# A change to a kernel

A Trainium2 kernel in raw Bass. Each change is traced through the code before it is run; then its result is given, and at the end why.

## The kernel

This version passes the check below.

~~~python
from contextlib import ExitStack, nullcontext
import concourse.bass as bass
from concourse import mybir
ALU = mybir.AluOpType
ACT = mybir.ActivationFunctionType
F32 = mybir.dt.float32
U32 = mybir.dt.uint32
F32R = mybir.dt.float32r
P = 128
QUAD = 32
def dlrm_tower_kernel(nc, dense, ids, tables, W1, b1, W2, b2, W3, out):
    B, D = dense.shape
    F = ids.shape[1]
    NV = F + 1
    NT = B // P
    N1 = W1.shape[1]
    N2 = W2.shape[1]
    N1T, N2T = N1 // P, N2 // P
    ZC = 4
    DUP, ND = 4, 3
    ROWS = list(range(NV)) + list(range(DUP, DUP + ND))
    QUADS = [(10, 1, 23), (15, 11, 0), (19, 15, 6), (10, 7, 19)]
    GS = 4
    CH = 32
    NCH = P // CH
    BG = CH // GS // 2
    NPK = 6
    small = min(tb.shape[0] for tb in tables)
    picks = [v for v in range(1, NV) if tables[v - 1].shape[0] == small][-NPK:]
    R = 8
    ON_ACT = [1, 2, 2, 2, 2, 1]
    KP = small // R
    assert KP * R == small and small <= 2048 and KP <= P and B <= 512 and len(picks) == NPK == len(ON_ACT)
    TPG = 4
    gathered_vs = [v for v in range(NV) if v not in picks]
    GROUPS = [gathered_vs[n:n + TPG] for n in range(0, len(gathered_vs), TPG)]
    NG = len(GROUPS)
    GPE = NG // 2
    assert D == P and B % (2 * P) == 0 and N1T == 4 and N2T == 2 and NG == 6
    assert NCH == 4 and len(ROWS) <= QUAD and BG * GS * NV <= 512
    def runs(vs):
        out, n = [], 0
        while n < len(vs):
            m = n + 1
            while m < len(vs) and vs[m] == vs[m - 1] + 1:
                m += 1
            out.append((n, vs[n], m - n))
            n = m
        return out
    dense_t = dense.rearrange("(p t) d -> p t d", t=NT)
    ids_t = ids.bitcast(U32).rearrange("(p t) f -> p t f", t=NT)
    with ExitStack() as ctx:
        def sb(name, shape, dt=F32):
            return ctx.enter_context(nc.sbuf_tensor(name, shape, dt))
        def psum(name, shape):
            return ctx.enter_context(nc.psum_tensor(name, shape, F32))
        def sem(name):
            return ctx.enter_context(nc.semaphore(name))
        def two(name):
            return [sem(name + "0"), sem(name + "1")]
        ident = sb("ident", [P, P])
        idx = sb("idx", [P, 2, F], U32)
        vecs = sb("vecs", [P, 2, NV, D])
        vecsT = sb("vecsT", [P, 2, P, QUAD])
        denseT = sb("denseT", [P, 2, P])
        Z = sb("Z", [P, ZC, P])
        Wz = sb("Wz", [P, ZC, N1])
        Wda = sb("Wda", [P, N1])
        Wdb = sb("Wdb", [P, N1])
        Wd = sb("Wd", [P, N1])
        W2s = sb("W2s", [P, N1T, N2])
        NR = N1T + 2 * N2T
        rows = sb("rows", [NR, P])
        cols = sb("cols", [P, NR])
        h1 = sb("h1", [P, N1T, P])
        h2 = sb("h2", [P, N2T, P])
        y = sb("y", [1, P, NT])
        zeros = sb("zeros", [P, N1])
        ids_all = sb("ids_all", [P, NT, F], U32)
        idsf = sb("idsf", [P, NT, F])
        idsT = sb("idsT", [F, B], F32R)
        ident_r = sb("ident_r", [F, F], F32R)
        row_no = sb("row_no", [P, R])
        row_neg = sb("row_neg", [P, R])
        wanted = sb("wanted", [KP, NPK, B])
        table = sb("table", [KP, NPK, R, D])
        onehot = sb("onehot", [KP, 2, R, B], F32R)
        tab_hi = sb("tab_hi", [KP, NPK, R, D], F32R)
        tab_lo = sb("tab_lo", [KP, 2, R, D], F32R)
        picked = sb("picked", [P, NPK, B])
        gram = psum("gram", [P, 3, 2, 512])
        mlp = psum("mlp", [P, 2, 512])
        BUFFER = [0, 1, 2, 0]
        tp_bank = [gram[:, n // 2, n % 2, :] for n in (2, 3, 4, 5, 2, 3)]
        l2_acc = [mlp[:, 0, 0:P], gram[:, 0, 0, 0:P]]
        spread_ids = [gram[:, n // 2, n % 2, :] for n in range(NPK)]
        l3_acc = mlp[0:1, 1, 0:P]
        idx_loaded = two("idx_loaded")
        dense_loaded = two("dense_loaded")
        gathered = [[sem(f"gathered{s}_{g}") for g in range(NG)] for s in range(2)]
        ids_all_loaded = sem("ids_all_loaded")
        idsf_ready = sem("idsf_ready")
        idsT_full = sem("idsT_full")
        idsT_ready = sem("idsT_ready")
        row_no_ready = sem("row_no_ready")
        table_loaded = [sem(f"table_loaded{u}") for u in range(NPK)]
        hi_ready = sem("hi_ready")
        lo_ready = sem("lo_ready")
        ids_spread = sem("ids_spread")
        wanted_ready = sem("wanted_ready")
        apart_ready = sem("apart_ready")
        onehot_dve = sem("onehot_dve")
        onehot_act = sem("onehot_act")
        selected = sem("selected")
        picked_ready = sem("picked_ready")
        last_placed = sem("last_placed")
        ident_zero = sem("ident_zero")
        ident_ready = sem("ident_ready")
        zeros_ready = sem("zeros_ready")
        wz_zeroed = sem("wz_zeroed")
        pad_zeroed = sem("pad_zeroed")
        wz_loaded = sem("wz_loaded")
        wd_loaded = sem("wd_loaded")
        wd_ready = sem("wd_ready")
        w2_loaded = sem("w2_loaded")
        rows_loaded = sem("rows_loaded")
        cols_full = sem("cols_full")
        cols_ready = sem("cols_ready")
        tile_transposed = sem("tile_transposed")
        tp_full = two("tp_full")
        tp_copied = two("tp_copied")
        gram_full = sem("gram_full")
        lower_filled = two("lower_filled")
        gram_copied = two("gram_copied")
        l1_full = two("l1_full")
        h1_ready = two("h1_ready")
        l2_full = two("l2_full")
        h2_ready = two("h2_ready")
        l3_full = sem("l3_full")
        y_copied = sem("y_copied")
        y_stored = sem("y_stored")
        block = ctx.enter_context(nc.Block())
        def made(u, on_act):
            return sum(n if on_act else R - n for n in ON_ACT[:u])
        SETUP_GROUPS = [[], [0], [1], [2, 3], [4, 5], []]
        assert len(SETUP_GROUPS) == NPK and NPK <= 6
        def wz_parts():
            def column(k, p, g):
                rows, upper, lower = QUADS[k]
                return (upper if p < rows else lower) + g
            def run(x, y, k, p, g, dp, dg):
                n = 0
                while (y + n < NV and p < len(ROWS) and g < ZC
                       and (column(k, p, g), ROWS[p]) == ((x, y + n) if dp else (y + n, x))):
                    n, p, g = n + 1, p + dp, g + dg
                return n
            found = {}
            for x in range(NV - 1):
                y = x + 1
                while y < NV:
                    n, *place = max((run(x, y, k, p, g, dp, 1 - dp), k, p, g, dp) for k in range(4)
                                    for p in range(len(ROWS)) for g in range(ZC) for dp in (0, 1))
                    assert n, "a pair has no place"
                    found[x, y] = n, place
                    y += n
            parts, done = [], set()
            for (x, y), (n, (k, p, g, dp)) in found.items():
                if (x, y) in done:
                    continue
                row = D + x * (NV - 1) - x * (x - 1) // 2 + y - x - 1
                p0 = QUAD * k + p
                if dp:
                    parts.append((Wz[p0:p0 + n, g, :], W1[row:row + n, :]))
                elif found.get((x + 1, y)) == (n, [k, p + 1, g, 0]):
                    done.add((x + 1, y))
                    apart = NV - 2 - x
                    parts.append((Wz[p0:p0 + 2, g:g + n, :],
                                  W1[row:row + 2 * apart, :].rearrange("(o g) n -> o g n", o=2)[:, 0:n, :]))
                else:
                    parts.append((Wz[p0:p0 + 1, g:g + n, :],
                                  W1[row:row + n, :].rearrange("(o g) n -> o g n", o=1)))
            return parts
        def if_next(eng, i, s):
            return eng.If(i < NT // 2 - 1) if s else nullcontext()
        def after(i, s):
            return (i + 1, 0) if s else (i, 1)
        @block.sync
        def _(sp):
            def load_dense(t, s):
                sp.dma_start(vecs[:, s, 0, :], dense_t[:, t, :]).then_inc(dense_loaded[s], 16)
            def load_table(u):
                sp.dma_start(table[:, u], tables[picks[u] - 1].rearrange("(p r) d -> p r d", r=R)
                             ).then_inc(table_loaded[u], 16)
            sp.dma_start(ids_all[:], ids_t).then_inc(ids_all_loaded, 16)
            load_table(0)
            load_table(1)
            load_dense(0, 0)
            sp.dma_start(rows[0:N1T, :], b1.rearrange("(n p) -> n p", p=P)).then_inc(rows_loaded, 16)
            sp.dma_start(rows[N1T:N1T + N2T, :], b2.rearrange("(n p) -> n p", p=P)).then_inc(rows_loaded, 16)
            sp.dma_start(rows[N1T + N2T:NR, :], W3.rearrange("(n p) o -> n (p o)", p=P)).then_inc(rows_loaded, 16)
            for u in range(2, NPK):
                load_table(u)
            load_dense(1, 1)
            sp.dma_start(Wda[:], W1[0:D, :]).then_inc(wd_loaded, 16)
            sp.dma_start(Wdb[:], W1[W1.shape[0] - D:W1.shape[0], :]).then_inc(wd_loaded, 16)
            sp.wait_ge(wz_zeroed, 1)
            for dst, src in wz_parts():
                sp.dma_start(dst, src).then_inc(wz_loaded, 16)
            sp.dma_start(W2s[:], W2.rearrange("(k p) n -> p k n", p=P)).then_inc(w2_loaded, 16)
            with sp.Fori(1, NT // 2) as i:
                for s in range(2):
                    sp.wait_ge(tile_transposed, 2 * i + s - 1)
                    sp.dma_start(idx[:, s, :], ids_t[:, 2 * i + s, :]).then_inc(idx_loaded[s], 16)
                    load_dense(2 * i + s, s)
            sp.wait_ge(y_copied, NT)
            sp.dma_start(out.rearrange("b o -> o b"), y[:].rearrange("o p t -> o (p t)")).then_inc(y_stored, 16)
            sp.wait_ge(y_stored, 16)
        @block.gpsimd
        def _(pool):
            nc.gpsimd.memset(ident[:], 0.0).then_inc(ident_zero, 1)
            nc.gpsimd.iota(row_no[:], [[1, R]], base=0, channel_multiplier=R,
                           allow_small_or_imprecise_dtypes=True).then_inc(row_no_ready, 1)
            nc.gpsimd.iota(row_neg[:], [[-1, R]], base=0, channel_multiplier=-R,
                           allow_small_or_imprecise_dtypes=True).then_inc(row_no_ready, 1)
            pool.wait_ge(ident_zero, 1)
            nc.gpsimd.affine_select(out=ident[:], in_=ident[:], compare_op=ALU.not_equal, fill=1.0, base=0,
                                    pattern=[[-1, P]], channel_multiplier=1).then_inc(ident_ready, 1)
            def gather(s, ids_of_tile):
                for g, vs in enumerate(GROUPS):
                    for v in vs:
                        if v:
                            nc.gpsimd.indirect_dma_start(
                                vecs[:, s, v, :], None, tables[v - 1],
                                bass.IndirectOffsetOnAxis(ids_of_tile[:, v - 1:v], 0)).then_inc(gathered[s][g], 16)
            for s in range(2):
                pool.wait_ge(ids_all_loaded, 16)
                gather(s, ids_all[:, s, :])
            with pool.Fori(1, NT // 2) as i:
                for s in range(2):
                    pool.wait_ge(tile_transposed, 2 * i + s - 1)
                    pool.wait_ge(idx_loaded[s], 16 * i)
                    gather(s, idx[:, s, :])
        def copy_out(e, eng, copy, relu):
            def transposes(i, s, groups):
                for g in groups:
                    if g % 2 != e:
                        continue
                    eng.wait_ge(tp_full[e], GPE * (2 * i + s) + g // 2 + 1)
                    if g == 0:
                        copy(denseT[:, s, :], tp_bank[0][:, 0:P])
                    for n, v0, nv in runs(GROUPS[g]):
                        last = copy(vecsT[:, s, :, v0:v0 + nv],
                                    tp_bank[g][:, n * P:(n + nv) * P].rearrange("d (v b) -> d b v", v=nv))
                        lo, hi = max(v0, DUP), min(v0 + nv, DUP + ND)
                        if lo < hi:
                            last = copy(vecsT[:, s, :, NV + lo - DUP:NV + hi - DUP],
                                        tp_bank[g][:, (n + lo - v0) * P:(n + hi - v0) * P].rearrange(
                                            "d (v b) -> d b v", v=hi - lo))
                    last.then_inc(tp_copied[e], 1)
            def products(i, s):
                for ch in range(NCH):
                    eng.wait_ge(gram_full, NCH * (2 * i + s) + ch + 1)
                    def fill(j, k, rows, c0):
                        src = gram[QUAD * j:QUAD * j + rows, BUFFER[ch], :, 0:BG * GS * NV].rearrange(
                            "r a (q j c) -> r j a q c", q=BG, j=GS)[:, j, :, :, c0:c0 + ZC]
                        dst = Z[QUAD * k:QUAD * k + rows, :, CH * ch:CH * (ch + 1)].rearrange(
                            "r c (a q j) -> r j a q c", q=BG, j=GS)[:, j]
                        return copy(dst, src)
                    for j in (2 * e, 2 * e + 1):
                        for k, (rows, upper, lower) in enumerate(QUADS):
                            last = fill(j, k, QUAD, lower)
                        last.then_inc(lower_filled[e], 1)
                    for j in (2 * e, 2 * e + 1):
                        eng.wait_ge(lower_filled[e], 2 * (NCH * (2 * i + s) + ch) + j - 2 * e + 1)
                        for k, (rows, upper, lower) in enumerate(QUADS):
                            last = fill(j, k, rows, upper)
                    last.then_inc(gram_copied[e], 1)
            def layer1(i, s):
                eng.wait_ge(l1_full[e], 2 * i + s + 1)
                for n in (2 * e, 2 * e + 1):
                    last = relu(h1[:, n, :], mlp[:, e, (n % 2) * P:(n % 2 + 1) * P], cols[:, n:n + 1])
                last.then_inc(h1_ready[e], 1)
            def layer2(i, s):
                eng.wait_ge(l2_full[e], 2 * i + s + 1)
                relu(h2[:, e, :], l2_acc[e], cols[:, N1T + e:N1T + e + 1]).then_inc(h2_ready[e], 1)
            return transposes, products, layer1, layer2
        @block.vector
        def _(dve):
            def relu(dst, src, bias):
                return nc.vector.tensor_scalar(dst, src, bias, 0.0, ALU.add, ALU.max)
            transposes, products, layer1, layer2 = copy_out(0, dve, nc.vector.tensor_copy, relu)
            nc.vector.memset(zeros[:], 0.0).then_inc(zeros_ready, 1)
            dve.wait_ge(zeros_ready, 1)
            for g in range(ZC):
                if g == ZC // 2:
                    dve.wait_ge(ids_all_loaded, 16)
                    nc.vector.tensor_copy(idsf[:], ids_all[:]).then_inc(idsf_ready, 1)
                    dve.wait_ge(ident_ready, 1)
                    nc.vector.tensor_copy(ident_r[:], ident[0:F, 0:F]).then_inc(idsT_ready, 1)
                last = nc.vector.tensor_copy(Wz[:, g, :], zeros[:])
            last.then_inc(wz_zeroed, 1)
            dve.wait_ge(idsT_full, 1)
            nc.vector.tensor_copy(idsT[:], mlp[0:F, 0, :]).then_inc(idsT_ready, 1)
            dve.wait_ge(row_no_ready, 2)
            for u in range(NPK):
                dve.wait_ge(wanted_ready, u + 1)
                if u >= 2:
                    dve.wait_ge(selected, u - 1)
                for r in range(R - ON_ACT[u]):
                    nc.vector.tensor_scalar(onehot[:, u % 2, r, :], wanted[:, u, :], row_no[0:KP, r:r + 1],
                                            None, ALU.is_equal).then_inc(onehot_dve, 1)
                dve.wait_ge(hi_ready, u + 1)
                nc.vector.tensor_tensor(tab_lo[:, u % 2], table[:, u], tab_hi[:, u].bitcast(F32),
                                        ALU.subtract).then_inc(lo_ready, 1)
                if u == 2:
                    dve.wait_ge(cols_full, 1)
                    nc.vector.tensor_copy(cols[:], gram[:, 0, 0, 0:NR]).then_inc(cols_ready, 1)
                if u >= 1:
                    transposes(0, 0, SETUP_GROUPS[u - 1])
            dve.wait_ge(wd_loaded, 32)
            nc.vector.tensor_tensor(Wd[:], Wda[:], Wdb[:], ALU.add).then_inc(wd_ready, 1)
            transposes(0, 0, SETUP_GROUPS[NPK - 1])
            with dve.Fori(0, NT // 2) as i:
                for s in range(2):
                    products(i, s)
                    with if_next(dve, i, s):
                        transposes(*after(i, s), [0, 2])
                    layer1(i, s)
                    layer2(i, s)
                    dve.wait_ge(l3_full, 2 * i + s + 1)
                    nc.vector.tensor_copy(y[:, :, bass.ds(2 * i + s, 1)].rearrange("o p t -> o (p t)"),
                                          l3_acc).then_inc(y_copied, 1)
                    with if_next(dve, i, s):
                        transposes(*after(i, s), [4])
        @block.scalar
        def _(act):
            def relu(dst, src, bias):
                return nc.scalar.activation(dst, src, ACT.Relu, bias=bias)
            transposes, products, layer1, layer2 = copy_out(1, act, nc.scalar.copy, relu)
            def place_picked(i, s, u):
                first = (2 * i + s) * P if isinstance(i, int) else nc.s_assert_within((2 * i + s) * P, 0, B - P)
                nc.scalar.copy(vecsT[:, s, :, picks[u]], picked[:, u, bass.ds(first, P)])
            act.wait_ge(zeros_ready, 1)
            for s in range(2):
                pad = QUAD - len(ROWS)
                last = nc.scalar.copy(vecsT[:, s, :, len(ROWS):QUAD],
                                      zeros[:, 0:P * pad].rearrange("p (b v) -> p b v", v=pad))
            last.then_inc(pad_zeroed, 1)
            act.wait_ge(row_no_ready, 2)
            def spread(u):
                act.wait_ge(ids_spread, u + 1)
                nc.scalar.copy(wanted[:, u, :], spread_ids[u][0:KP]).then_inc(wanted_ready, 1)
            def high_part(u):
                act.wait_ge(table_loaded[u], 16)
                nc.scalar.copy(tab_hi[:, u], table[:, u]).then_inc(hi_ready, 1)
            def one_hot(u):
                if u >= 2:
                    act.wait_ge(selected, u - 1)
                act.wait_ge(wanted_ready, u + 1)
                rs = range(R - ON_ACT[u], R)
                for r in rs:
                    nc.scalar.activation(onehot[:, u % 2, r, :], wanted[:, u, :], ACT.Abs,
                                         bias=row_neg[0:KP, r:r + 1]).then_inc(apart_ready, 1)
                for n, r in enumerate(rs):
                    act.wait_ge(apart_ready, made(u, True) + n + 1)
                    nc.scalar.activation(onehot[:, u % 2, r, :], onehot[:, u % 2, r, :].bitcast(F32), ACT.Relu,
                                         bias=1.0, scale=-1.0).then_inc(onehot_act, 1)
            def keep_picked(u):
                act.wait_ge(selected, u + 1)
                nc.scalar.copy(picked[:, u, :], mlp[:, u % 2, :]).then_inc(picked_ready, 1)
            high_part(0)
            for u in (0, 1):
                spread(u)
            for u in range(NPK):
                one_hot(u)
                if u + 1 < NPK:
                    high_part(u + 1)
                for v in (2 * u + 2, 2 * u + 3):
                    if v < NPK:
                        spread(v)
                if u >= 1:
                    keep_picked(u - 1)
                    act.wait_ge(picked_ready, u)
                    place_picked(0, 0, u - 1)
                    transposes(0, 0, SETUP_GROUPS[u - 1])
            transposes(0, 0, SETUP_GROUPS[NPK - 1])
            act.wait_ge(cols_ready, 1)
            act.wait_ge(selected, NPK)
            nc.scalar.copy(vecsT[:, 0, :, picks[-1]], mlp[:, (NPK - 1) % 2, 0:P]).then_inc(last_placed, 1)
            keep_picked(NPK - 1)
            with act.Fori(0, NT // 2) as i:
                for s in range(2):
                    products(i, s)
                    with if_next(act, i, s):
                        transposes(*after(i, s), [1])
                        for u in range(NPK):
                            place_picked(*after(i, s), u)
                    layer1(i, s)
                    layer2(i, s)
                    with if_next(act, i, s):
                        transposes(*after(i, s), [3, 5])
        @block.tensor
        def _(pe):
            def transposes(i, s, groups):
                t = 2 * i + s
                for g in groups:
                    e = g % 2
                    if g >= 4:
                        pe.wait_ge(tp_copied[e], GPE * t + 1)
                    elif not isinstance(i, int):
                        for half in range(2):
                            pe.wait_ge(gram_copied[half], NCH * (t - 1) + (3 if g >= 2 else 2))
                    if g == 0:
                        pe.wait_ge(dense_loaded[s], 16 * (i + 1))
                    pe.wait_ge(gathered[s][g], 16 * (len(GROUPS[g]) - (g == 0)) * (i + 1))
                    for n, v in enumerate(GROUPS[g]):
                        last = nc.tensor.transpose(tp_bank[g][:, n * P:(n + 1) * P], vecs[:, s, v, :], ident[:])
                    last.then_inc(tp_full[e], 1)
            def dense_layer1(s, e):
                for n in (2 * e, 2 * e + 1):
                    nc.tensor.matmul(mlp[:, n // 2, (n % 2) * P:(n % 2 + 1) * P], Wd[:, n * P:(n + 1) * P],
                                     denseT[:, s, :], start=(n % 2 == 0), stop=False, skip_group_check=True)
            def products(i, s):
                t = 2 * i + s
                for e in range(2):
                    pe.wait_ge(tp_copied[e], GPE * (t + 1))
                for ch in range(NCH):
                    if ch == 3:
                        for e in range(2):
                            pe.wait_ge(gram_copied[e], NCH * t + 1)
                    for m in range(CH // GS):
                        b = CH * ch + GS * m
                        o = (m % BG) * GS * NV
                        last = nc.tensor.matmul(
                            gram[:, BUFFER[ch], m // BG, o:o + GS * NV],
                            vecsT[:, s, b:b + GS, :].rearrange("d b v -> d (b v)"),
                            vecsT[:, s, b:b + GS, 0:NV], start=True, stop=True)
                        if ch == 0 and m == 0:
                            last.then_inc(tile_transposed, 1)
                    last.then_inc(gram_full, 1)
            def layers12(i, s):
                t = 2 * i + s
                for e in range(2):
                    pe.wait_ge(gram_copied[e], NCH * (t + 1))
                pe.wait_ge(wz_loaded, 16 * len(wz_parts()))
                for n in range(N1T):
                    for g in range(ZC):
                        last = nc.tensor.matmul(mlp[:, n // 2, (n % 2) * P:(n % 2 + 1) * P],
                                                Wz[:, g, n * P:(n + 1) * P], Z[:, g, :], start=False,
                                                stop=(g == ZC - 1), skip_group_check=True)
                    if n % 2:
                        last.then_inc(l1_full[n // 2], 1)
                pe.wait_ge(w2_loaded, 16)
                for half in range(2):
                    pe.wait_ge(h1_ready[half], t + 1)
                    for e in range(N2T):
                        for n in (2 * half, 2 * half + 1):
                            last = nc.tensor.matmul(l2_acc[e], W2s[:, n, e * P:(e + 1) * P], h1[:, n, :],
                                                    start=(n == 0), stop=(n == N1T - 1))
                        if half:
                            last.then_inc(l2_full[e], 1)
            def layer3(i, s):
                for e in range(N2T):
                    pe.wait_ge(h2_ready[e], 2 * i + s + 1)
                    last = nc.tensor.matmul(l3_acc, cols[:, N1T + N2T + e:N1T + N2T + e + 1],
                                            h2[:, e, :], start=(e == 0), stop=(e == N2T - 1))
                last.then_inc(l3_full, 1)
            pe.wait_ge(ident_ready, 1)
            pe.wait_ge(idsf_ready, 1)
            for t in range(NT):
                last = nc.tensor.transpose(mlp[0:F, 0, t * P:(t + 1) * P], idsf[:, t, :], ident[:])
            last.then_inc(idsT_full, 1)
            pe.wait_ge(idsT_ready, 2)
            def spread(u):
                v = picks[u]
                nc.tensor.matmul(spread_ids[u], ident_r[:, v - 1:v].to_broadcast([F, P]), idsT[:],
                                 start=True, stop=True).then_inc(ids_spread, 1)
            for u in range(4):
                spread(u)
            for u in range(NPK):
                if u >= 2:
                    pe.wait_ge(picked_ready, u - 1)
                pe.wait_ge(hi_ready, u + 1)
                for r in range(R):
                    if r < R - ON_ACT[u]:
                        pe.wait_ge(onehot_dve, made(u, False) + r + 1)
                    else:
                        pe.wait_ge(onehot_act, made(u, True) + r - (R - ON_ACT[u]) + 1)
                    nc.tensor.matmul(mlp[:, u % 2, :], tab_hi[:, u, r, :], onehot[:, u % 2, r, :],
                                     start=(r == 0), stop=False)
                pe.wait_ge(lo_ready, u + 1)
                for r in range(R):
                    last = nc.tensor.matmul(mlp[:, u % 2, :], tab_lo[:, u % 2, r, :], onehot[:, u % 2, r, :],
                                            start=False, stop=(r == R - 1))
                last.then_inc(selected, 1)
                if u == 0:
                    for v in range(4, NPK):
                        spread(v)
                if u == 1:
                    pe.wait_ge(wanted_ready, NPK)
                    pe.wait_ge(rows_loaded, 48)
                    nc.tensor.transpose(gram[:, 0, 0, 0:NR], rows[:], ident[0:NR, 0:NR]).then_inc(cols_full, 1)
                transposes(0, 0, SETUP_GROUPS[u])
            pe.wait_ge(wd_ready, 1)
            pe.wait_ge(picked_ready, NPK - 1)
            dense_layer1(0, 0)
            pe.wait_ge(pad_zeroed, 1)
            pe.wait_ge(cols_ready, 1)
            pe.wait_ge(last_placed, 1)
            with pe.Fori(0, NT // 2) as i:
                for s in range(2):
                    products(i, s)
                    with if_next(pe, i, s):
                        transposes(*after(i, s), [0, 1, 2])
                    dense_layer1(s, 1)
                    layers12(i, s)
                    with if_next(pe, i, s):
                        transposes(*after(i, s), [3])
                    layer3(i, s)
                    with if_next(pe, i, s):
                        transposes(*after(i, s), [4, 5])
                        pe.wait_ge(y_copied, 2 * i + s + 1)
                        dense_layer1(1 - s, 0)
_TABLES = [f'tbl_{f}' for f in range(26)]
_INS = ['r_dense_features', 'ids'] + _TABLES + ['W_top1', 'b_top1', 'W_top2', 'b_top2', 'W_top3']
def kernel(**inputs):
    import numpy as np
    import concourse.bacc as bacc
    from concourse.bass_utils import run_bass_kernel_spmd
    nc = bacc.Bacc("TRN2", target_bir_lowering=False, num_devices=1)
    arrays, aps = {}, {}
    for name in _INS:
        a = np.ascontiguousarray(inputs[name])
        arrays[f"in_{name}_dram"] = a
        aps[name] = nc.dram_tensor(f"in_{name}_dram", a.shape, mybir.dt.from_np(a.dtype), kind="ExternalInput").ap()
    out = nc.dram_tensor("out_0_dram", (aps['ids'].shape[0], 1), F32, kind="ExternalOutput").ap()
    dlrm_tower_kernel(nc, aps['r_dense_features'], aps['ids'], [aps[t] for t in _TABLES], aps['W_top1'],
                      aps['b_top1'], aps['W_top2'], aps['b_top2'], aps['W_top3'], out)
    r = run_bass_kernel_spmd(nc, [arrays], core_ids=[0])
    return r.results[0]["out_0_dram"]
~~~

## The check

Each version is built for the chip and then run in the instruction-level simulator with its race detector on. The run must end, and the outputs must be finite and agree with the reference within bounds. A version can fail by a data race, a semaphore race, a deadlock, NaN or inf, wrong values, a read of memory that it has not written, or a refusal by the build. The simulator fills memory that was never written with NaN and refuses most reads of bytes that still belong to an earlier tile.

## Change 1, to the kernel above

~~~diff
--- before.py
+++ after.py
@@ -24,16 +24,17 @@
     CH = 32
     NCH = P // CH
     BG = CH // GS // 2
-    NPK = 6
+    NPK = 7
     small = min(tb.shape[0] for tb in tables)
     picks = [v for v in range(1, NV) if tables[v - 1].shape[0] == small][-NPK:]
     R = 8
-    ON_ACT = [1, 2, 2, 2, 2, 1]
+    ON_ACT = [1, 2, 2, 2, 2, 2, 1]
     KP = small // R
     assert KP * R == small and small <= 2048 and KP <= P and B <= 512 and len(picks) == NPK == len(ON_ACT)
     TPG = 4
     gathered_vs = [v for v in range(NV) if v not in picks]
-    GROUPS = [gathered_vs[n:n + TPG] for n in range(0, len(gathered_vs), TPG)]
+    FULL = (len(gathered_vs) - 1) // TPG * TPG
+    GROUPS = [gathered_vs[n:n + TPG] for n in range(0, FULL, TPG)] + [gathered_vs[FULL:-1], gathered_vs[-1:]]
     NG = len(GROUPS)
     GPE = NG // 2
     assert D == P and B % (2 * P) == 0 and N1T == 4 and N2T == 2 and NG == 6
@@ -85,7 +86,7 @@
         wanted = sb("wanted", [KP, NPK, B])
         table = sb("table", [KP, NPK, R, D])
         onehot = sb("onehot", [KP, 2, R, B], F32R)
-        tab_hi = sb("tab_hi", [KP, NPK, R, D], F32R)
+        tab_hi = sb("tab_hi", [KP, 3, R, D], F32R)
         tab_lo = sb("tab_lo", [KP, 2, R, D], F32R)
         picked = sb("picked", [P, NPK, B])
         gram = psum("gram", [P, 3, 2, 512])
@@ -93,7 +94,7 @@
         BUFFER = [0, 1, 2, 0]
         tp_bank = [gram[:, n // 2, n % 2, :] for n in (2, 3, 4, 5, 2, 3)]
         l2_acc = [mlp[:, 0, 0:P], gram[:, 0, 0, 0:P]]
-        spread_ids = [gram[:, n // 2, n % 2, :] for n in range(NPK)]
+        spread_ids = [gram[:, n // 2 % 3, n % 2, :] for n in range(NPK)]
         l3_acc = mlp[0:1, 1, 0:P]
         idx_loaded = two("idx_loaded")
         dense_loaded = two("dense_loaded")
@@ -142,8 +143,8 @@
         block = ctx.enter_context(nc.Block())
         def made(u, on_act):
             return sum(n if on_act else R - n for n in ON_ACT[:u])
-        SETUP_GROUPS = [[], [0], [1], [2, 3], [4, 5], []]
-        assert len(SETUP_GROUPS) == NPK and NPK <= 6
+        SETUP_GROUPS = [[], [], [0, 1], [2], [3], [4, 5], []]
+        assert len(SETUP_GROUPS) == NPK and NPK <= 8
         def wz_parts():
             def column(k, p, g):
                 rows, upper, lower = QUADS[k]
@@ -310,9 +311,9 @@
                     nc.vector.tensor_scalar(onehot[:, u % 2, r, :], wanted[:, u, :], row_no[0:KP, r:r + 1],
                                             None, ALU.is_equal).then_inc(onehot_dve, 1)
                 dve.wait_ge(hi_ready, u + 1)
-                nc.vector.tensor_tensor(tab_lo[:, u % 2], table[:, u], tab_hi[:, u].bitcast(F32),
+                nc.vector.tensor_tensor(tab_lo[:, u % 2], table[:, u], tab_hi[:, u % 3].bitcast(F32),
                                         ALU.subtract).then_inc(lo_ready, 1)
-                if u == 2:
+                if u == 3:
                     dve.wait_ge(cols_full, 1)
                     nc.vector.tensor_copy(cols[:], gram[:, 0, 0, 0:NR]).then_inc(cols_ready, 1)
                 if u >= 1:
@@ -352,7 +353,7 @@
                 nc.scalar.copy(wanted[:, u, :], spread_ids[u][0:KP]).then_inc(wanted_ready, 1)
             def high_part(u):
                 act.wait_ge(table_loaded[u], 16)
-                nc.scalar.copy(tab_hi[:, u], table[:, u]).then_inc(hi_ready, 1)
+                nc.scalar.copy(tab_hi[:, u % 3], table[:, u]).then_inc(hi_ready, 1)
             def one_hot(u):
                 if u >= 2:
                     act.wait_ge(selected, u - 1)
@@ -367,7 +368,7 @@
                                          bias=1.0, scale=-1.0).then_inc(onehot_act, 1)
             def keep_picked(u):
                 act.wait_ge(selected, u + 1)
-                nc.scalar.copy(picked[:, u, :], mlp[:, u % 2, :]).then_inc(picked_ready, 1)
+                nc.scalar.copy(picked[:, u, :], mlp[:, (NPK - u) % 2, :]).then_inc(picked_ready, 1)
             high_part(0)
             for u in (0, 1):
                 spread(u)
@@ -375,9 +376,8 @@
                 one_hot(u)
                 if u + 1 < NPK:
                     high_part(u + 1)
-                for v in (2 * u + 2, 2 * u + 3):
-                    if v < NPK:
-                        spread(v)
+                for later in range(2 * u + 2, min(2 * u + 4, NPK)):
+                    spread(later)
                 if u >= 1:
                     keep_picked(u - 1)
                     act.wait_ge(picked_ready, u)
@@ -386,7 +386,7 @@
             transposes(0, 0, SETUP_GROUPS[NPK - 1])
             act.wait_ge(cols_ready, 1)
             act.wait_ge(selected, NPK)
-            nc.scalar.copy(vecsT[:, 0, :, picks[-1]], mlp[:, (NPK - 1) % 2, 0:P]).then_inc(last_placed, 1)
+            nc.scalar.copy(vecsT[:, 0, :, picks[-1]], mlp[:, 1, 0:P]).then_inc(last_placed, 1)
             keep_picked(NPK - 1)
             with act.Fori(0, NT // 2) as i:
                 for s in range(2):
@@ -473,6 +473,8 @@
             pe.wait_ge(idsT_ready, 2)
             def spread(u):
                 v = picks[u]
+                if u >= 6:
+                    pe.wait_ge(wanted_ready, u - 5)
                 nc.tensor.matmul(spread_ids[u], ident_r[:, v - 1:v].to_broadcast([F, P]), idsT[:],
                                  start=True, stop=True).then_inc(ids_spread, 1)
             for u in range(4):
@@ -486,17 +488,17 @@
                         pe.wait_ge(onehot_dve, made(u, False) + r + 1)
                     else:
                         pe.wait_ge(onehot_act, made(u, True) + r - (R - ON_ACT[u]) + 1)
-                    nc.tensor.matmul(mlp[:, u % 2, :], tab_hi[:, u, r, :], onehot[:, u % 2, r, :],
+                    nc.tensor.matmul(mlp[:, (NPK - u) % 2, :], tab_hi[:, u % 3, r, :], onehot[:, u % 2, r, :],
                                      start=(r == 0), stop=False)
                 pe.wait_ge(lo_ready, u + 1)
                 for r in range(R):
-                    last = nc.tensor.matmul(mlp[:, u % 2, :], tab_lo[:, u % 2, r, :], onehot[:, u % 2, r, :],
+                    last = nc.tensor.matmul(mlp[:, (NPK - u) % 2, :], tab_lo[:, u % 2, r, :], onehot[:, u % 2, r, :],
                                             start=False, stop=(r == R - 1))
                 last.then_inc(selected, 1)
                 if u == 0:
-                    for v in range(4, NPK):
-                        spread(v)
-                if u == 1:
+                    for later in range(4, NPK):
+                        spread(later)
+                if u == 2:
                     pe.wait_ge(wanted_ready, NPK)
                     pe.wait_ge(rows_loaded, 48)
                     nc.tensor.transpose(gram[:, 0, 0, 0:NR], rows[:], ident[0:NR, 0:NR]).then_inc(cols_full, 1)
~~~

### Trace

1. The hunks in order.
 - `NPK = 7` and `ON_ACT` gets a seventh entry. `GROUPS` is cut so the last group has one vector.
 - `tab_hi` shrinks from NPK slots to 3.
 - `spread_ids` wraps over the six `gram` banks.
 - `SETUP_GROUPS` has seven entries, with [0, 1] at index 2. Its assert is loosened.
 - Vector: `tab_lo` reads `tab_hi[:, u % 3]`, and the `cols` copy moves to u == 3.
 - Scalar: `high_part` writes slot u % 3. `keep_picked` reads `mlp[:, (NPK - u) % 2]`, the spread loop is rewritten, and the last placement reads `mlp[:, 1]`.
 - Tensor: `spread(6)` gains a wait, matmuls use bank (NPK - u) % 2, and the `cols` transpose moves to u == 2.

2. Groups. NV = 27, so `gathered_vs` has 20 entries. FULL = 19 // 4 * 4 = 16. The groups have sizes 4, 4, 4, 4, 3, 1, so NG = 6 and GPE = 3.
 - Pool increments `gathered[s][g]` once for each v other than 0. PE waits for `16 * (len(GROUPS[g]) - (g == 0)) * (i + 1)`, which is 48 for groups 0 and 4, 64 for groups 1 to 3, and 16 for group 5 on the first trip.
 - Each group is nonempty, so `last` is defined. The widest needs 4 * 128 = 512 columns, one bank.

3. Do all 27 vectors still reach `vecsT`? Gathered ones go through `runs`, picked ones through `place_picked` or the `last_placed` copy. The duplicates at columns 27 to 29 (v = 4, 5, 6) are filled only by `transposes`. A seventh pick with v in 4..6 would leave its duplicate unwritten. The table shapes are not printed. Likewise `len(picks) == NPK` needs seven smallest tables. Both depend on unseen shapes, so they remain a residual risk, not a finding.

4. `tab_hi` with three slots. `high_part(u + 1)` runs in ACT trip u.
 - u = 2: it writes slot 0, last used by pick 0. `one_hot(2)` has already executed `act.wait_ge(selected, 1)`. `selected` = 1 comes from PE's last low-part matmul of pick 0, and the skill page on TensorE says matmuls complete in program order, so the high-part reads are done too.
 - DVE's read for pick 0 precedes `lo_ready` = 1, on which PE waited before those low-part matmuls. That orders it by the same chain.
 - u = 5: slot 0 again (pick 6), old user pick 3, wait `selected` >= 4, which is picks 0 to 3. The last trip has no `high_part`. Trips 0 and 1 fill slots 1 and 2 fresh.
 - New content is read after `hi_ready` >= u + 1 on both PE and DVE. The slots are safe.

5. `onehot` and `tab_lo` keep two slots. At u = 6 DVE and ACT wait `selected` >= 5, covering pick 4, the previous user of slot 0. ACT's counts: `made(6, True)` = 1+2+2+2+2+2 = 11, then one more for `ON_ACT[6]` = 1. DVE: `made(6, False)` = 48 - 11 = 37, and PE's waits run 38 to 44, matching seven increments.

6. The `mlp` banks. (7 - u) % 2 gives 1, 0, 1, 0, 1, 0, 1.
 - Bank 0 earlier held the id transposes. PE waited `idsT_ready` >= 2, and both increments are needed, including the copy from `mlp[0:F, 0, :]`. Pick 1 then starts clean with `start=(r == 0)`.
 - Pick u overwrites pick u - 2. PE waits `picked_ready` >= u - 1, which is that copy. At u = 6 this is 5, pick 4 copied.
 - After the loop `dense_layer1(0, 0)` writes bank 0, last held by pick 5. `pe.wait_ge(picked_ready, NPK - 1)` is 6, so pick 5 has been copied out.
 - Pick 6 is in bank 1, as `mlp[:, 1, 0:P]` reads. Does `keep_picked(6)` finish before `dense_layer1(s, 1)` writes bank 1? `products` at ch 3 waits `gram_copied[1]` >= 1, a later ACT instruction. ACT is strict FIFO, and PE afterwards issues the bank 1 write. ACT's own `lower_filled[1]` wait before that increment additionally follows the copy.

7. The seven spreads. Index 6 maps to `gram[:, 0, 0]`, as index 0 does.
 - PE issues spreads 0 to 3, then after pick 0 spreads 4, 5 and 6. The last waits `wanted_ready` >= 1, which is ACT's copy of bank 0 for pick 0. ACT does that before its pick loop, so no cycle forms.
 - ACT reads 2, 3 in trip 0, then 4, 5 in trip 1, and `range(6, 7)` gives 6 in trip 2. Later ranges are empty. Its waits run up to `ids_spread` >= 7, and seven matmuls increment it.

8. The `cols` transpose and setup groups. At PE u = 2 `wanted_ready` >= 7 is awaited. ACT reaches spread 6 in trip 2 before `keep_picked(1)`, needing only `selected` >= 1 and `table_loaded[3]`. Thus no deadlock.
 - That wait frees banks 0 to 5 before the `cols` transpose into bank 0 and groups 0 and 1 into banks 2 and 3. Groups 2 and 3 use banks 4 and 5 later.
 - DVE copies `cols` at u = 3, after `lo_ready` = 4. PE's end of u = 2 does not need anything after that. PE's loop writes of bank 0 wait `cols_ready`.

9. Walk of setup transposes. PE issues groups 0, 1 after pick 2, then 2 after pick 3, 3 after pick 4, and 4, 5 after pick 5. DVE and ACT consume `SETUP_GROUPS[u - 1]` in trip u, so groups 0 and 1 in trip 3.
 - Group 4 in bank 2 waits `tp_copied[0]` >= 1 and group 5 in bank 3 waits `tp_copied[1]` >= 1. These are group 0 and group 1, already consumable in trip 3.
 - DVE waits `tp_full[0]` at 1, 2, 3 for groups 0, 2, 4. ACT waits `tp_full[1]` at 1, 2, 3 for 1, 3, 5. Each side's per-pick work precedes its group wait, so PE pick u never needs a copy behind that pick's own transposes.
 - `denseT` is copied in DVE trip 3 and `wd_ready` follows trip 6 on DVE; PE waits it before `dense_layer1(0, 0)`.

10. `picked` order. ACT trip u waits `picked_ready` >= u before `place_picked(0, 0, u - 1)`, covering picks 0 to 5 for tile 0. Pick 6 uses the direct copy. For tile 1, `picked[:, 6]` is read after the ACT `lower_filled` waits in `products`, each counting later work on that strict FIFO engine, so the write is complete.

11. Space, at B = 512. `table` +4096, `wanted` +2048 and `picked` +2048 against `tab_hi` -12288 bytes leaves -4096 per partition. Smaller B only reduces it. One new semaphore, `table_loaded6`, is added. The new operands keep their shapes and dtypes.

12. Weighing. The riskiest new access is the overwrite of a `tab_hi` slot. It is closed by `act.wait_ge(selected, u - 1)` in `one_hot`, with `pe.wait_ge(lo_ready, u + 1)` carrying DVE's read. The wrapped bank 0 is closed by `pe.wait_ge(wanted_ready, u - 5)`. Only the unseen table shapes of step 3 could bring a build assertion or an unfilled duplicate. The forecast is a pass.

Verdict before the run: it passes the check (chance of passing: 88 in 100).

### Result

The version passed the check.

## Why change 1 passed

A near version failed with a data race:

~~~text
PsumBankConflict: PSUM bank conflict (core 0): Activation READ(mlp) and the earlier PE WRITE(mlp) both use PSUM bank 6, partitions 0-31, and nothing orders them: the earlier instruction is PE instruction #146 and engine Activation is only synchronized with PE instructions through #144.
Prior Instruction I-1566 :  PE Matmult out=[dt.float32@mlp_set+128:[[1024, 128], [1, 128]]] in=[dt.float32@denseT_set:[[256, 128], [1, 128]], dt.float32@Wd_set+128:[[512, 128], [1, 128]]] start_tensor_calc=False stop_tensor_calc=False tile_size=(128, 128) tile_position=(0, 0) 
[cut]
~~~

From that version to this one:

~~~diff
--- before.py
+++ after.py
@@ -369,5 +369,5 @@
             def keep_picked(u):
                 act.wait_ge(selected, u + 1)
-                nc.scalar.copy(picked[:, u, :], mlp[:, u % 2, :]).then_inc(picked_ready, 1)
+                nc.scalar.copy(picked[:, u, :], mlp[:, (NPK - u) % 2, :]).then_inc(picked_ready, 1)
             high_part(0)
             for u in (0, 1):
@@ -387,5 +387,5 @@
             act.wait_ge(cols_ready, 1)
             act.wait_ge(selected, NPK)
-            nc.scalar.copy(vecsT[:, 0, :, picks[-1]], mlp[:, (NPK - 1) % 2, 0:P]).then_inc(last_placed, 1)
+            nc.scalar.copy(vecsT[:, 0, :, picks[-1]], mlp[:, 1, 0:P]).then_inc(last_placed, 1)
             keep_picked(NPK - 1)
             with act.Fori(0, NT // 2) as i:
@@ -489,9 +489,9 @@
                     else:
                         pe.wait_ge(onehot_act, made(u, True) + r - (R - ON_ACT[u]) + 1)
-                    nc.tensor.matmul(mlp[:, u % 2, :], tab_hi[:, u % 3, r, :], onehot[:, u % 2, r, :],
+                    nc.tensor.matmul(mlp[:, (NPK - u) % 2, :], tab_hi[:, u % 3, r, :], onehot[:, u % 2, r, :],
                                      start=(r == 0), stop=False)
                 pe.wait_ge(lo_ready, u + 1)
                 for r in range(R):
-                    last = nc.tensor.matmul(mlp[:, u % 2, :], tab_lo[:, u % 2, r, :], onehot[:, u % 2, r, :],
+                    last = nc.tensor.matmul(mlp[:, (NPK - u) % 2, :], tab_lo[:, u % 2, r, :], onehot[:, u % 2, r, :],
                                             start=False, stop=(r == R - 1))
                 last.then_inc(selected, 1)
~~~

The easiest place to break is the hand-over of the two `mlp` banks to the tower. After the picks, PE's only wait on ACT's copies before `dense_layer1(0, 0)` is `pe.wait_ge(picked_ready, NPK - 1)`, which is 6; `pe.wait_ge(wd_ready, 1)` concerns only DVE. That covers the `keep_picked` copies of picks 0 to 5. `dense_layer1(0, 0)` then writes `mlp[:, 0]`, while ACT may still be reading pick 6. The code is therefore sound only if the last pick sits in the other bank.

With seven picks, the old index `u % 2` puts pick 6 in bank 0. The near version ran that way. Its message reports an Activation read of `mlp` against a PE matmul from `denseT` and `Wd` in PSUM bank 6. ACT was synchronized with PE only through #144, and the write is #146. The read is likely the last placement or `keep_picked(6)`; the message does not say which.

The passing version uses `(NPK - u) % 2`: pick 6 gets bank 1, and pick 5, in bank 0, is covered by the wait for 6. The last placement reads `mlp[:, 1, 0:P]` to match. Before the change, six picks with `u % 2` put pick 5 in bank 1, which gave the same protection. The first bank 1 write, `dense_layer1(0, 1)`, comes after `gram_copied[1]` reaches 1, signalled by later ACT work.

On a chip. No chip run of this version is shown, and a pass in the simulator leaves that open.

The trace in hindsight. The forecast was right. Step 6 decided it: pick 6 in bank 1, pick 5 copied before `dense_layer1(0, 0)`.
Step 8 is false in "needing only `selected` >= 1 and `table_loaded[3]`": spread 6 on ACT also waits `ids_spread` >= 7. PE issues that matmul before pick 1, so no cycle follows.
Step 10 infers "so the write is complete" from strict FIFO, and step 6 leans on it too; queue order alone does not state completion, but both steps rest on a wait that counts later ACT work, so this was supported.
Step 12 ranked the `tab_hi` overwrite as riskiest, whereas the near run points to the `mlp` parity.
Step 3 rested on unprinted table shapes. The pass settles the seven-table assertion and the duplicates for the tested shapes.

To carry over. When the number of rounds through two alternating PSUM banks changes parity, recheck which bank the last round leaves occupied, and whether the next writer's wait covers that round's reader or only the one before it.
